# A change to a kernel

A Trainium2 kernel in raw Bass. Each change is traced through the code before it is run; then its result is given, and at the end why.

## The kernel

This version passes the check below. Parts that the changes do not touch are left out, as marked.

~~~python
from contextlib import ExitStack
import concourse.bass as bass
from concourse import mybir
F32 = mybir.dt.float32
BF16 = mybir.dt.bfloat16
ALU = mybir.AluOpType
ACT = mybir.ActivationFunctionType
AX_X = mybir.AxisListType.X
P = 128
B, S, D = 2, 1024, 128
T = B * S
NT = T // P
TB = S // P
CH = 512
NCH = T // CH
# ... lines 16 to 20 left out
H1, KV1, D1 = 8, 4, 128
GQ = H1 // KV1
# ... lines 23 to 31 left out
        self.engine, self.sem, self.n = engine, sem, 0
# ... lines 33 to 38 left out
def normalise(dve, chain, dst, src, work, stat, eps, root_asked, root_given, turn):
    total, square_total, variance, root, inverse = (stat[:, i, :] for i in range(5))
    centred, squares = work
    chain.after(dve.reduce_sum(total, src, AX_X))
    chain.after(dve.scalar_tensor_tensor(out=centred, in0=over_features(total), scalar=-1.0 / D, in1=src,
                                         op0=ALU.mult, op1=ALU.add))
    chain.after(dve.tensor_tensor(squares, centred, centred, ALU.mult))
    chain.after(dve.reduce_sum(square_total, squares, AX_X))
    dve.tensor_scalar(variance, square_total, 1.0 / D, eps, ALU.mult, ALU.add).then_inc(root_asked, 1)
    dve.wait_ge(root_given, turn + 1)
    chain.after(dve.reciprocal(inverse, root))
    chain.after(dve.tensor_tensor(dst, centred, over_features(inverse), ALU.mult))
# ... lines 51 to 53 left out
def transpose_tiles(pe, dst_bank, src, identity, chunk):
    for c in range(CH // P):
        last = pe.transpose(dst_bank[:, c * P:(c + 1) * P], src[:, chunk * (CH // P) + c, :], identity)
    return last
# ... lines 58 to 60 left out
        def sb(name, shape, dt=F32):
            return ctx.enter_context(nc.sbuf_tensor(name, shape, dt))
        def sem(name):
            return ctx.enter_context(nc.semaphore(name))
        normed = sb("l0_normed", [P, NT, D])
        centred = sb("l0_centred", [P, NT, D])
        squares = sb("l0_squares", [P, NT, D])
        normedT = sb("l0_normedT", [P, T])
        stat = sb("l0_stat", [P, 5, NT])
# ... lines 70 to 74 left out
        x_in, w_in = sem("x_in"), sem("w_in")
        dve_step, root_asked, root_given = sem("dve_step"), sem("root_asked"), sem("root_given")
        normed_ready, tr_ready, tr_out = sem("normed_ready"), sem("tr_ready"), sem("tr_out")
        qk_ready, hi_ready, rest_ready = sem("qk_ready"), sem("hi_ready"), sem("rest_ready")
        mid_ready, lo_ready = sem("mid_ready"), sem("lo_ready")
        v_ready, v_out, parts_out = sem("v_ready"), sem("v_out"), sem("parts_out")
# ... lines 81 to 165 left out
    SLOTS = 8
    ctx = ExitStack()
    with ctx:
        def sb(name, shape, dt=F32):
            return ctx.enter_context(nc.sbuf_tensor(name, shape, dt))
        def ps(name, shape):
            return ctx.enter_context(nc.psum_tensor(name, shape, F32))
        def sem(name):
            return ctx.enter_context(nc.semaphore(name))
# ... lines 175 to 177 left out
        probs = sb("probs", [P, SLOTS, S])
        heads = [sb(f"heads{i}", [P, CH]) for i in range(2)]
        inverse = sb("inverse", [P, 2, P // 8])
        maxima = sb("maxima", [P, 2 * TB])
        shift = sb("shift", [2 * TB, 2, P], BF16)
        scores = [ps(f"scores{i}", [P, S]) for i in range(2)]
        summed = ps("summed", [P, CH])
        turned = ps("turned", [P, CH])
        loaded = [sem(f"loaded{i}") for i in range(2)]
        staged, ones_set = sem("staged"), sem("ones_set")
        score_ready, prob_ready = sem("score_ready"), sem("prob_ready")
        prob_free, summed_free = sem("prob_free"), sem("summed_free")
        heads_ready, turned_ready, written, dve_step = sem("heads_ready"), sem("turned_ready"), sem("written"), sem("dve_step")
        plain_ready, max_ready, maxT_ready, shift_ready = sem("plain_ready"), sem("max_ready"), sem("maxT_ready"), sem("shift_ready")
        shift_in = [sem(f"shift_in{i}") for i in range(2)]
# ... lines 193 to 196 left out
                def load(pair, par):
                    for x in range(2):
                        head = bass.ds(pair * (2 * HD0) + x * HD0, HD0)
                        for n, (q_part, k_part) in enumerate(((0, 0), (0, 1), (0, 2), (1, 0), (1, 1), (2, 0))):
                            rows_n = slice(x * SLOT + n * HD0, x * SLOT + (n + 1) * HD0)
                            sp.dma_start(q_stack[par][rows_n, :], q_dram[q_part, head, :]).then_inc(loaded[par], 16)
                            sp.dma_start(k_stack[par][rows_n, :], k_dram[k_part, head, :]).then_inc(loaded[par], 16)
# ... lines 204 to 274 left out
                def score(par, k, x, n):
                    r = x * SLOT
                    for half in range(2):
                        last = pe.matmul(scores[x][:, half * CH:(half + 1) * CH],
                                         k_stack[par][r:r + rows, k * P:(k + 1) * P],
                                         q_stack[par][r:r + rows, half * CH:(half + 1) * CH], start=True, stop=True)
                    last.then_inc(score_ready, 1)
# ... lines 282 to 328 left out
        last = dve.max(out=top[:, tile, :], in_=padded[:, tile, 0:experts])
# ... lines 330 to 332 left out
        last = dve.match_replace(out=marked[:, tile, :], in_to_replace=wanted[:, tile, :],
                                 in_values=padded[:, tile, :], imm_value=HIGH)
# ... lines 335 to 341 left out
def layer0_mixture(nc, t, d):
    NP0 = E0 * F0 // P
    NU = NP0 + 1
    pad = E0 + 8 - K0
    ctx = ExitStack()
    with ctx:
        def sb(name, shape, dt=F32):
            return ctx.enter_context(nc.sbuf_tensor(name, shape, dt))
        def ps(name, shape, dt=F32):
            return ctx.enter_context(nc.psum_tensor(name, shape, dt))
        def sem(name):
            return ctx.enter_context(nc.semaphore(name))
        normed = sb("m0_normed", [P, NT, D])
        centred = sb("m0_centred", [P, NT, D])
        squares = sb("m0_squares", [P, NT, D])
        inT = sb("m0_inT", [P, T])
        stat = sb("m0_stat", [P, 5, NT])
# ... lines 359 to 372 left out
        weight = sb("m0_weight", [P, NT, E0])
# ... lines 374 to 379 left out
        weighed = sb("m0_weighed", [P, NP0, CH])
        outT = sb("m0_outT", [P, CH])
        identity16 = sb("m0_identity16", [P, P], BF16)
        hid_bank = [ps(f"m0_hid{i}", [P, CH]) for i in range(2)]
        wgt_bank = [ps(f"m0_wgt{i}", [P, CH]) for i in range(2)]
        sum_bank, turn_bank = ps("m0_sum", [P, CH]), ps("m0_turn", [P, NT // 4, D])
        gate_bank = ps("m0_gate", [P, NT, E0])
        part_bank = ps("m0_part", [3 * E0, CH], BF16)
        w_in, dve_step, root_asked, root_given = sem("w_in"), sem("dve_step"), sem("root_asked"), sem("root_given")
        low_set, normed_ready, tr_ready, tr_out = sem("low_set"), sem("normed_ready"), sem("tr_ready"), sem("tr_out")
        gate_ready, prob_ready, cast_ready = sem("gate_ready"), sem("prob_ready"), sem("cast_ready")
        parts_ready, partT_ready, partT_out = sem("parts_ready"), sem("partT_ready"), sem("partT_out")
        hid_ready, act_ready, wgt_ready, weighed_ready = sem("hid_ready"), sem("act_ready"), sem("wgt_ready"), sem("weighed_ready")
        sum_ready, out_ready, turn_ready, added = sem("sum_ready"), sem("out_ready"), sem("turn_ready"), sem("added")
        NW = 15
        with nc.Block() as block:
            @block.sync
            def _(sp):
                def load(dst, src):
                    sp.dma_start(dst, src).then_inc(w_in, 16)
# ... lines 400 to 426 left out
            def _(dve):
# ... lines 428 to 456 left out
                with dve.Fori(0, NCH) as c:
# ... lines 458 to 463 left out
                    xs = t.x[:, :, :].rearrange("p t d -> p (t d)")[:, bass.ds(c * CH, CH)]
                    dve.tensor_tensor(xs, turn_bank[:, :, :].rearrange("p t d -> p (t d)"), xs, ALU.add).then_inc(added, 1)
            @block.scalar
            def _(act):
# ... lines 468 to 471 left out
                with act.Fori(0, NCH) as c:
                    for m in range(NU):
                        act.wait_ge(hid_ready, c * NU + (m + 1))
# ... lines 475 to 478 left out
                        act.activation(hidden[:, m, :], hid_bank[m % 2][:, :], ACT.Gelu, bias=b1[:, m:m + 1]).then_inc(act_ready, 1)
                    act.wait_ge(sum_ready, c + 1)
                    act.wait_ge(turn_ready, c)
                    act.activation(outT[:, :], sum_bank[:, :], ACT.Identity, bias=bs2[:, 0:1]).then_inc(out_ready, 1)
            @block.tensor
            def _(pe):
                pe.wait_ge(normed_ready, 1)
                for c in range(NCH):
                    transpose_tiles(pe, (hid_bank + wgt_bank)[c], normed, t.identity[:, :], c).then_inc(tr_ready, 1)
                pe.wait_ge(w_in, 16 * NW)
                pe.wait_ge(tr_out, NCH)
# ... lines 490 to 492 left out
                pe.wait_ge(cast_ready, 2)
# ... lines 494 to 502 left out
                with pe.Fori(0, NCH) as c:
                    cols = bass.ds(c * CH, CH)
                    def up(m):
                        if m < NP0:
                            pe.wait_ge(weighed_ready, c * NP0 + max(m - 1, 0))
                        pe.wait_ge(act_ready, c * NU + max(m - 1, 0))
                        w = w1[:, m, :, :].rearrange("p e f -> p (e f)") if m < NP0 else ws1[:, :]
                        pe.matmul(hid_bank[m % 2][:, :], w, inT[:, cols], start=True, stop=True).then_inc(hid_ready, 1)
                        if m < NP0:
                            pe.matmul(wgt_bank[m % 2][:, :], spread[:, m, :], weightT[:, cols], start=True, stop=True).then_inc(wgt_ready, 1)
                    pe.wait_ge(out_ready, c)
                    up(0)
                    up(1)
                    pe.matmul(sum_bank[:, :], b2x3[:, :], weightT32[:, cols], start=True, stop=False)
                    for m in range(NU):
                        if m + 2 < NU:
                            up(m + 2)
                        if m < NP0:
                            pe.wait_ge(weighed_ready, c * NP0 + (m + 1))
                            pe.matmul(sum_bank[:, :], w2[:, m, :], weighed[:, m, :], start=False, stop=False)
                        else:
                            pe.wait_ge(act_ready, c * NU + NU)
                            pe.matmul(sum_bank[:, :], ws2[:, :], hidden[:, m, :], start=False, stop=True).then_inc(sum_ready, 1)
                    pe.wait_ge(out_ready, c + 1)
                    pe.wait_ge(added, c)
# ... lines 528 to 563 stand in the diff
            return ctx.enter_context(nc.sbuf_tensor(name, shape, dt))
        def ps(name, shape):
            return ctx.enter_context(nc.psum_tensor(name, shape, F32))
        def sem(name):
# ... lines 568 to 574 stand in the diff
        w_o = sb("a1_wo", [P, GQ, D])
        kT = sb("a1_kT", [P, B, S])
# ... lines 577 to 811 stand in the diff
    ctx = ExitStack()
    with ctx:
        def sb(name, shape, dt=F32):
            return ctx.enter_context(nc.sbuf_tensor(name, shape, dt))
        def ps(name, shape, dt=F32):
            return ctx.enter_context(nc.psum_tensor(name, shape, dt))
        def sem(name):
            return ctx.enter_context(nc.semaphore(name))
        normed = sb("m1_normed", [P, NT, D])
        centred = sb("m1_centred", [P, NT, D])
        squares = sb("m1_squares", [P, NT, D])
        inT = sb("m1_inT", [P, T])
        stat = sb("m1_stat", [P, 5, NT])
        scale = sb("m1_scale", [P, D])
# ... lines 826 to 835 left out
        weight = sb("m1_weight", [P, NT, E1])
# ... lines 837 to 841 left out
        identity16 = sb("m1_identity16", [P, P], BF16)
        linear, sigm = sb("m1_linear", [P, 4, CH]), sb("m1_sigm", [P, 4, CH])
        gated, weighed = sb("m1_gated", [P, 4, CH]), sb("m1_weighed", [P, 4, CH])
# ... lines 845 to 847 left out
        sum_bank = [ps(f"m1_sum{i}", [P, CH]) for i in range(NCH)]
        gate_bank = hid_bank[0][:, 0:NT * E1].rearrange("p (t e) -> p t e", e=E1)
        w_in, dve_step, root_asked, root_given = sem("w_in"), sem("dve_step"), sem("root_asked"), sem("root_given")
        low_set, normed_ready, tr_ready, tr_out = sem("low_set"), sem("normed_ready"), sem("tr_ready"), sem("tr_out")
        gate_ready, exp_asked, exp_given, cast_ready = sem("gate_ready"), sem("exp_asked"), sem("exp_given"), sem("cast_ready")
# ... lines 853 to 857 left out
        sum_out, turn_ready, added, stored = sem("sum_out"), sem("turn_ready"), sem("added"), sem("stored")
        NW = 8
        N = 2 * NCH
        with nc.Block() as block:
            @block.sync
            def _(sp):
                def load(dst, src):
                    sp.dma_start(dst, src).then_inc(w_in, 16)
                def load_expert(e, par):
                    sp.dma_start(w1[par][:, :], d["L1_ffn_mlp1_w"][bass.ds(e * P, P), :]).then_inc(expert_in[par], 16)
# ... lines 868 to 881 left out
                for c in range(NCH):
                    sp.wait_ge(added, c + 1)
                    b, first = c // (NCH // B), c % (NCH // B) * CH
# ... lines 885 to 958 left out
            def _(act):
# ... lines 960 to 969 left out
            def _(pe):
# ... lines 971 to 978 left out
                pe.wait_ge(cast_ready, 1)
                pe.wait_ge(parts_ready, 1)
                for c in range(NCH):
                    if c >= 2:
                        pe.wait_ge(partT_out, c - 1)
                    half = wgt_bank[c % 2][0:3 * E1, 0:CH // 2].bitcast(BF16)
# ... lines 985 to 990 left out
                with pe.Fori(0, E1 // 2) as i:
                    def up(n):
                        par, c = divmod(n, NCH)
                        cols = slice(c * CH, (c + 1) * CH)
# ... lines 995 to 998 left out
                        pe.matmul(hid_bank[n % 2][:, :], w1[par][:, :], inT[:, cols], start=True, stop=True).then_inc(hid_ready, 1)
                        pe.wait_ge(weighed_ready, i * N + max(n - 1, 0))
                        pe.matmul(wgt_bank[n % 2][:, :], spread[par][:, :], weightT[:, cols], start=True, stop=True).then_inc(wgt_ready, 1)
# ... lines 1002 to 1010 left out
                for c in range(NCH):
                    pe.wait_ge(sum_out, c + 1)
                    for k in range(4):
                        last = pe.transpose((hid_bank + wgt_bank)[c][:, k * P:(k + 1) * P], outT[:, (4 * c + k) * P:(4 * c + k + 1) * P],
                                            t.identity[:, :])
                    last.then_inc(turn_ready, 1)
def two_layers(nc, d, out):
    t = Tensors()
    ctx = ExitStack()
    with ctx:
        def sb(name, shape, dt=F32):
            return ctx.enter_context(nc.sbuf_tensor(name, shape, dt))
        t.x = sb("x", [P, NT, D])
        t.identity = sb("identity", [P, P])
        t.mask32 = sb("mask32", [P, P])
        t.seen = sb("seen", [P, P])
        t.rope = sb("rope", [P, 4, S])
        t.values0 = sb("values0", [P, B * H0 * TB * HD0])
        t.attn0 = sb("attn0", [P, B * H0 * TB * HD0])
        t.parts_dram = [nc.dram_tensor(f"{name}_parts", (3, B * P, S), BF16, kind="Internal").ap() for name in ("q", "k")]
# ... lines 1031 to 1037 stand in the diff
    f32 = np.float32
    half = (np.arange(0, D1, 2, dtype=f32) / f32(D1)).astype(f32)
    inverse_frequency = (f32(1.0) / np.power(f32(10000.0), half)).astype(f32)
    angle = np.outer(np.arange(S, dtype=f32), inverse_frequency).astype(f32)
    cos, sin = np.cos(angle).T, np.sin(angle).T
    cos, sin = np.concatenate([cos, cos]), np.concatenate([-sin, sin])
    scale = f32(1.0) / np.sqrt(f32(D1))
    rope = np.stack([cos * scale, sin * scale, cos, sin]).astype(f32)
    spread0 = np.zeros((3, E0, E0 * F0 // P, P), f32)
    for e in range(E0):
        m, side = divmod(e, 2)
# ... lines 1049 to 1081 left out
~~~

## The check

Each version is built for the chip and then run in the instruction-level simulator with its race detector on. The run must end, and the outputs must be finite and agree with the reference within bounds. A version can fail by a data race, a semaphore race, a deadlock, NaN or inf, wrong values, a read of memory that it has not written, or a refusal by the build. The simulator fills memory that was never written with NaN and refuses most reads of bytes that still belong to an earlier tile.

## Change 1, to the kernel above

~~~diff
--- before.py
+++ after.py
@@ -528,36 +528,54 @@
                     for k in range(4):
                         last = pe.transpose(turn_bank[:, k, :], outT[:, k * P:(k + 1) * P], t.identity[:, :])
                     last.then_inc(turn_ready, 1)
-NBLK = S // CH
-UNITS = [(b, q) for b in range(B) for q in range(GQ)]
-TILES = [(b, q, blk, j) for b, q in UNITS for blk in range(NBLK) for j in range(4 * blk + 4)]
-NTILE = len(TILES)
-UTILE = NTILE // len(UNITS)
-BLOCKS = [(b, q, blk) for b, q in UNITS for blk in range(NBLK)]
-BLOCK_OF = [BLOCKS.index((b, q, blk)) for b, q, blk, j in TILES]
-LAST_OF = [max(n for n in range(NTILE) if BLOCK_OF[n] == k) for k in range(len(BLOCKS))]
-DIAGONAL = [j >= 4 * blk for _, _, blk, j in TILES]
-SKIPPED = [max(0, j - 4 * blk) * P for _, _, blk, j in TILES]
-NDIAG = sum(DIAGONAL)
-AHEAD = 2
-def attention_order(exact):
-    runs = [range(u * UTILE, (u + 1) * UTILE) for u in range(len(UNITS))] if exact else [range(NTILE)]
-    for unit, run in enumerate(runs):
-        if exact:
-            yield "maxima", unit
-        for i in range(len(run) + AHEAD):
-            if i < len(run):
-                yield "score", run[i]
-            if i >= AHEAD:
-                n = run[i - AHEAD]
-                yield "use", n
-                if n != run[0] and BLOCK_OF[n - 1] != BLOCK_OF[n]:
-                    yield "close", BLOCK_OF[n - 1]
-        yield "close", BLOCK_OF[run[-1]]
-def layer1_attention(nc, t, d, exact):
-    NB, NU = len(BLOCKS), len(UNITS)
-    PSLOT, SSLOT = 8, 4
-    NR, NV = 2 * (1 + GQ) * B, 2 * B
+QB = 4
+BLOCKS = [(b, q, half) for b in range(B) for q in range(GQ) for half in range(TB // QB)]
+NB = len(BLOCKS)
+NS = NB * QB
+TURNS = [(k, j) for k in range(NB) for j in range(QB * (BLOCKS[k][2] + 1))]
+NTURN = len(TURNS)
+TURNED_BY = [sum(1 for k, _ in TURNS if k <= block) for block in range(NB)]
+NPROJ = 2 + 2 * GQ + 2
+NROT = NPROJ - 2
+def attention_order(last):
+    units = []
+    for k in range(NB):
+        width = QB * (BLOCKS[k][2] + 1)
+        ahead = [QB * (k + 1) + c for c in range(QB)] if k + 1 < NB or not last else []
+        scores_at = [0, 0, 1, 2] if width == QB else [0, 1, 3, 5]
+        if k == 0:
+            units = [(1, u) for u in range(NPROJ)]
+        if k == NB // 2:
+            units = [] if last else [(0, u) for u in range(NPROJ)]
+        placed = None
+        for j in range(width + 1):
+            if j < width:
+                yield "turn", (k, j)
+            if placed:
+                yield "place", placed
+                placed = None
+            for n in (n for at, n in zip(scores_at, ahead) if at == j):
+                yield "score", n
+            if j >= 1:
+                yield "use", (k, j - 1)
+            if j == 2 and k:
+                yield "output", k - 1
+            if j == 3 and k:
+                yield "close", k - 1
+            if units and j % 2 and j < width:
+                placed = units.pop(0)
+                yield "project", placed
+        if placed:
+            yield "place", placed
+        yield "take", k
+    yield "output", NB - 1
+    yield "close", NB - 1
+def bank_before(last, step):
+    users = [e for e in attention_order(last) if e[0] in ("project", "output")]
+    i = users.index(step)
+    return users[i - 1] if i else None
+def layer1_attention(nc, t, d):
+    SLOTS = 4
     ctx = ExitStack()
     with ctx:
         def sb(name, shape, dt=F32):
@@ -568,7 +586,6 @@
             return ctx.enter_context(nc.semaphore(name))
         normed = sb("a1_normed", [P, NT, D])
         centred = sb("a1_centred", [P, NT, D])
-        squares = sb("a1_squares", [P, NT, D])
         stat = sb("a1_stat", [P, 5, NT])
         inT = sb("a1_inT", [P, T])
         w_q, w_k, w_v = sb("a1_wq", [P, GQ, D1]), sb("a1_wk", [P, D1]), sb("a1_wv", [P, D1])
@@ -577,235 +594,266 @@
         qT = sb("a1_qT", [P, B, GQ, S])
         v = sb("a1_v", [P, B, TB, D1])
         straight, crossed = sb("a1_straight", [P, 2, CH]), sb("a1_crossed", [P, 2, CH])
-        probs = sb("a1_probs", [P, PSLOT, CH])
-        weight = sb("a1_weight", [P, 2, CH])
+        probs = sb("a1_probs", [P, 2, QB, S])
+        turned = sb("a1_turned", [P, SLOTS, CH])
         headsT = sb("a1_headsT", [P, 2, CH])
-        inverse = sb("a1_inverse", [P, 2, 4])
-        part = sb("a1_part", [P, 2, 4, D])
-        ones = sb("a1_ones", [P, 1])
-        maxima = sb("a1_maxima", [P, TB])
-        shift = sb("a1_shift", [TB, 2, P], BF16)
-        shift_row = sb("a1_shift_row", [2, S], BF16)
-        ones2 = sb("a1_ones2", [2, P], BF16)
+        lowest = sb("a1_lowest", [P, 2 * QB])
+        weight = sb("a1_weight", [P, 4, QB])
+        inverse = sb("a1_inverse", [P, 4, QB])
+        part = sb("a1_part", [P, 2, QB, D])
         mask16, identity16 = sb("a1_mask16", [P, P], BF16), sb("a1_identity16", [P, P], BF16)
-        proj_bank = [ps(f"a1_proj{i}", [P, CH]) for i in range(2)]
-        out_bank, weight_bank = proj_bank
-        scores = ps("a1_scores", [P, SSLOT * CH])
-        sum_bank = [ps(f"a1_sum{i}", [P, CH]) for i in range(2)]
+        scores = [ps(f"a1_scores{i}", [P, S]) for i in range(2)]
+        turn_bank = [ps(f"a1_turn{i}", [P, CH]) for i in range(2)]
+        sum_bank, proj_bank = ps("a1_sum", [P, CH]), ps("a1_proj", [P, CH])
+        first_banks = [proj_bank] + turn_bank
         dve_step, root_asked, root_given = sem("dve_step"), sem("root_asked"), sem("root_given")
         normed_ready, tr_ready, tr_out = sem("normed_ready"), sem("tr_ready"), sem("tr_out")
-        w_in, wo_in, w_used, wo_used, ones_set = sem("w_in"), sem("wo_in"), sem("w_used"), sem("wo_used"), sem("ones_set")
+        w_in, wo_in, cast_ready = sem("w_in"), sem("wo_in"), sem("cast_ready")
         rot_ready, rot_taken, rotated = sem("rot_ready"), sem("rot_taken"), sem("rotated")
         v_ready, v_taken = sem("v_ready"), sem("v_taken")
-        score_ready, prob_ready, masked = sem("score_ready"), sem("prob_ready"), sem("masked")
-        used, weighed = sem("used"), sem("weighed")
-        heads_ready, weight_ready, out_ready, out_taken, added = (sem("heads_ready"), sem("weight_ready"), sem("out_ready"),
-                                                                  sem("out_taken"), sem("added"))
-        plain_ready, max_ready, maxT_ready, shift_ready, shift_in, inverse_ready = (
-            sem("plain_ready"), sem("max_ready"), sem("maxT_ready"), sem("shift_ready"), sem("shift_in"), sem("inverse_ready"))
-        def slot(n):
-            return scores[:, (n % SSLOT) * CH + SKIPPED[n]:(n % SSLOT + 1) * CH]
-        def prob(n):
-            return probs[:, n % PSLOT, SKIPPED[n]:CH]
-        def wait_probs(engine, g, n):
-            if DIAGONAL[n] and not exact:
-                engine.wait_ge(masked, g * NDIAG + sum(DIAGONAL[:n + 1]))
+        score_ready, lowest_ready, prob_ready = sem("score_ready"), sem("lowest_ready"), sem("prob_ready")
+        turn_ready, used = sem("turn_ready"), sem("used")
+        taken = [sem("taken_by_vector"), sem("taken_by_scalar")]
+        heads_ready, out_ready, out_taken, added = sem("heads_ready"), sem("out_ready"), sem("out_taken"), sem("added")
+        inverse_ready = sem("inverse_ready")
+        def from_one(n):
+            return n + 1
+        def place_of(b, u):
+            half = slice(u % 2 * CH, (u % 2 + 1) * CH)
+            if u < 2:
+                return kT[:, b, half]
+            if u < NROT:
+                return qT[:, b, (u - 2) // 2, half]
+            return v[:, b, u % 2 * QB:(u % 2 + 1) * QB, :].rearrange("p t d -> p (t d)")
+        def rotations(g, b, u):
+            return (g * (2 * NROT) + (NROT + u + 1)) if b else (g * (2 * NROT) + (2 * NROT + u + 1))
+        def copies(g, b, u):
+            return (g * 4 + (2 + u - NROT + 1)) if b else (g * 4 + (4 + u - NROT + 1))
+        def project(pe, bank, b, u):
+            if u < NROT:
+                w = w_k[:, :] if u < 2 else w_q[:, (u - 2) // 2, :]
+                first = b * S + u % 2 * CH
+                pe.matmul(bank[:, :], w, inT[:, first:first + CH], start=True, stop=True).then_inc(rot_ready, 1)
             else:
-                engine.wait_ge(prob_ready, g * NTILE + (n + 1))
+                for c in range(QB):
+                    first = b * S + (u % 2 * QB + c) * P
+                    last = pe.matmul(bank[:, c * P:(c + 1) * P], inT[:, first:first + P], w_v[:, :], start=True, stop=True)
+                last.then_inc(v_ready, 1)
+        def rotate(dve, bank, u, r):
+            table, cols = 2 if u < 2 else 0, slice(u % 2 * CH, (u % 2 + 1) * CH)
+            dve.tensor_tensor(straight[:, r % 2, :], bank[:, :], t.rope[:, table, cols], ALU.mult)
+            for half in range(2):
+                to, of = slice(half * 64, half * 64 + 64), slice(64 - half * 64, 128 - half * 64)
+                last = dve.tensor_tensor(crossed[to, r % 2, :], bank[of, :], t.rope[to, table + 1, cols], ALU.mult)
+            last.then_inc(rot_taken, 1)
+        def score(pe, n):
+            k, c = divmod(n, QB)
+            b, q, half = BLOCKS[k % NB]
+            tile = half * QB + c
+            width = (tile + 1) * P
+            for first in range(0, width, CH):
+                cols = min(CH, width - first)
+                pe.matmul(scores[n % 2][:, first:first + cols], qT[:, b, q, tile * P:(tile + 1) * P], kT[:, b, first:first + cols],
+                          start=True, stop=first + cols < width)
+            pe.matmul(scores[n % 2][:, width - P:width], identity16[:, :], mask16[:, :], start=False, stop=True).then_inc(score_ready, 1)
+        def row_width(n):
+            return (BLOCKS[n // QB % NB][2] * QB + n % QB + 1) * P
+        def find_lowest(dve, n):
+            dve.tensor_reduce(out=lowest[:, n % 8:n % 8 + 1], in_=scores[n % 2][:, 0:row_width(n)], op=ALU.max, axis=AX_X,
+                              negate=True).then_inc(lowest_ready, 1)
+        def exponentiate(act, n):
+            k, c = divmod(n, QB)
+            act.activation(probs[:, k % 2, c, 0:row_width(n)], scores[n % 2][:, 0:row_width(n)], ACT.Exp,
+                           bias=lowest[:, n % 8:n % 8 + 1], accum_out=weight[:, k % 4, c:c + 1]).then_inc(prob_ready, 1)
+        def skipped(k, j):
+            return max(0, j - BLOCKS[k][2] * QB) * P
+        def copy_turned(m):
+            k, j = TURNS[m]
+            return turned[:, m % SLOTS, skipped(k, j):CH], turn_bank[m % 2][:, skipped(k, j):CH]
+        def each_head(engine, body):
+            with engine.Fori(0, KV1 - 1) as g:
+                body(g, False)
+            body(KV1 - 1, True)
         with nc.Block() as block:
             @block.sync
             def _(sp):
-                with sp.Fori(0, KV1) as g:
-                    sp.wait_ge(w_used, g)
+                def load(g):
                     sp.dma_start(w_q[:, :, :].rearrange("p q d -> p (q d)"), d["L1_attn_Wq"][:, bass.ds(g * (GQ * D1), GQ * D1)]).then_inc(w_in, 16)
                     sp.dma_start(w_k[:, :], d["L1_attn_Wk"][:, bass.ds(g * D1, D1)]).then_inc(w_in, 16)
                     sp.dma_start(w_v[:, :], d["L1_attn_Wv"][:, bass.ds(g * D1, D1)]).then_inc(w_in, 16)
-                    sp.wait_ge(wo_used, g)
+                def load_out(g):
                     for q in range(GQ):
                         sp.dma_start(w_o[:, q, :], d["L1_attn_Wo"][bass.ds(g * (GQ * D1) + q * D1, D1), :]).then_inc(wo_in, 16)
+                load(0)
+                load_out(0)
+                with sp.Fori(0, KV1 - 1) as g:
+                    sp.wait_ge(v_ready, from_one(g * 4 + 4))
+                    load(g + 1)
+                    sp.wait_ge(out_ready, from_one(g * NB + NB))
+                    load_out(g + 1)
             @block.gpsimd
             def _(pool):
-                pool.memset(ones[:, :], 1.0).then_inc(ones_set, 1)
-                pool.memset(ones2[:, :], 1.0).then_inc(ones_set, 1)
-                pool.tensor_copy(mask16[:, :], t.mask32[:, :]).then_inc(ones_set, 1)
-                pool.tensor_copy(identity16[:, :], t.identity[:, :]).then_inc(ones_set, 1)
-                with pool.Fori(0, KV1) as g:
-                    for r in range(NR):
-                        b, i = divmod(r, NR // B)
-                        dst = (kT[:, b, :] if i < 2 else qT[:, b, (i - 2) // 2, :])[:, (i % 2) * CH:(i % 2 + 1) * CH]
-                        pool.wait_ge(rot_taken, g * NR + (r + 1))
-                        pool.tensor_tensor(dst, straight[:, r % 2, :], crossed[:, r % 2, :], ALU.add).then_inc(rotated, 1)
-                    for what, n in attention_order(exact):
-                        if what == "score" and DIAGONAL[n] and not exact:
-                            pool.wait_ge(prob_ready, g * NTILE + (n + 1))
-                            edge = probs[:, n % PSLOT, SKIPPED[n]:SKIPPED[n] + P]
-                            pool.tensor_tensor(edge, edge, t.seen[:, :], ALU.mult).then_inc(masked, 1)
+                pool.sem_inc(rotated, 1)
+                pool.sem_inc(added, 1)
+                pool.tensor_copy(mask16[:, :], t.mask32[:, :]).then_inc(cast_ready, 1)
+                pool.tensor_copy(identity16[:, :], t.identity[:, :]).then_inc(cast_ready, 1)
+                def add_rotation(b, u, count):
+                    pool.wait_ge(rot_taken, from_one(count))
+                    pool.tensor_tensor(place_of(b, u), straight[:, u % 2, :], crossed[:, u % 2, :], ALU.add).then_inc(rotated, 1)
+                for u in range(NROT):
+                    add_rotation(0, u, u + 1)
+                def body(g, last):
+                    for what, n in attention_order(last):
+                        if what == "place" and n[1] < NROT:
+                            add_rotation(*n, rotations(g, *n))
                         if what == "close":
-                            b, q, blk = BLOCKS[n]
-                            xs = t.x[:, b * TB + blk * 4:b * TB + blk * 4 + 4, :]
-                            pool.wait_ge(out_taken, g * NB + (n + 1))
-                            pool.wait_ge(added, g * NB + n)
+                            b, _, half = BLOCKS[n]
+                            xs = t.x[:, b * TB + half * QB:b * TB + half * QB + QB, :]
+                            pool.wait_ge(out_taken, from_one(g * NB + (n + 1)))
+                            pool.wait_ge(added, from_one(g * NB + n))
                             pool.tensor_tensor(xs, xs, part[:, n % 2, :, :], ALU.add).then_inc(added, 1)
+                each_head(pool, body)
             @block.vector
             def _(dve):
                 chain = Chain(dve, dve_step)
-                normalise(dve, chain, normed[:, :, :], t.x[:, :, :], (centred[:, :, :], squares[:, :, :]), stat, 1e-5,
+                for s in (rot_taken, lowest_ready, taken[0], out_taken, inverse_ready):
+                    dve.sem_inc(s, 1)
+                normalise(dve, chain, normed[:, :, :], t.x[:, :, :], (centred[:, :, :], normed[:, :, :]), stat, 1e-5,
                           root_asked, root_given, 0)
                 dve.engine_nop().then_inc(normed_ready, 1)
                 for c in range(NCH):
                     dve.wait_ge(tr_ready, c + 1)
-                    dve.tensor_copy(inT[:, c * CH:(c + 1) * CH], scores[:, c * CH:(c + 1) * CH]).then_inc(tr_out, 1)
-                with dve.Fori(0, KV1) as g:
-                    for r in range(NR):
-                        b, i = divmod(r, NR // B)
-                        u = b * (NR + NV) // B + i
-                        bank, table = proj_bank[u % 2], 2 if i < 2 else 0
-                        cols = slice((i % 2) * CH, (i % 2 + 1) * CH)
-                        dve.wait_ge(rot_ready, g * NR + (r + 1))
-                        dve.wait_ge(rotated, g * NR + max(r - 1, 0))
-                        dve.tensor_tensor(straight[:, r % 2, :], bank[:, :], t.rope[:, table, cols], ALU.mult)
-                        for half in range(2):
-                            to, of = slice(half * 64, half * 64 + 64), slice(64 - half * 64, 128 - half * 64)
-                            last = dve.tensor_tensor(crossed[to, r % 2, :], bank[of, :], t.rope[to, table + 1, cols], ALU.mult)
-                        last.then_inc(rot_taken, 1)
-                    for what, n in attention_order(exact):
-                        if what == "maxima":
-                            for qt in range(TB):
-                                dve.wait_ge(plain_ready, g * (NU * TB) + (n * TB + qt + 1))
-                                dve.reduce_max(maxima[:, qt:qt + 1], scores[:, (qt % 2) * 2 * CH:(qt % 2) * 2 * CH + (qt + 1) * P],
-                                               AX_X).then_inc(max_ready, 1)
-                            dve.wait_ge(maxT_ready, g * NU + (n + 1))
-                            mT = weight_bank[0:TB, P:2 * P]
-                            dve.tensor_scalar(shift[:, 0, :], mT, -1.0, None, ALU.mult).then_inc(inverse_ready, 1)
-                            dve.wait_ge(inverse_ready, g * (NU + NB) + (n + 2 * n + 1))
-                            dve.scalar_tensor_tensor(out=shift[:, 1, :], in0=mT, scalar=-1.0, in1=shift[:, 0, :],
-                                                     op0=ALU.mult, op1=ALU.subtract).then_inc(shift_ready, 1)
-                        if what == "use":
-                            k = BLOCK_OF[n]
-                            wait_probs(dve, g, n)
-                            dst = weight[:, k % 2, SKIPPED[n]:CH]
-                            if TILES[n][3] == 0:
-                                dve.wait_ge(weight_ready, g * NB + max(k - 1, 0))
-                                dve.tensor_copy(dst, prob(n)).then_inc(weighed, 1)
-                            else:
-                                dve.wait_ge(weighed, g * NTILE + n)
-                                dve.tensor_tensor(dst, dst, prob(n), ALU.add).then_inc(weighed, 1)
+                    dve.tensor_copy(inT[:, c * CH:(c + 1) * CH], scores[c // 2][:, c % 2 * CH:(c % 2 + 1) * CH]).then_inc(tr_out, 1)
+                for u in range(NROT):
+                    dve.wait_ge(rot_ready, from_one(u + 1))
+                    if u >= 2:
+                        dve.wait_ge(rotated, from_one(u - 1))
+                    rotate(dve, first_banks[u % 3], u, u)
+                for n in range(QB):
+                    dve.wait_ge(score_ready, from_one(n + 1))
+                    find_lowest(dve, n)
+                def body(g, last):
+                    for what, n in attention_order(last):
+                        if what == "turn" and TURNS.index(n) % 2 == 0:
+                            m = TURNS.index(n)
+                            dve.wait_ge(turn_ready, from_one(g * NTURN + (m + 1)))
+                            dve.wait_ge(used, from_one(g * NTURN + max(m - SLOTS + 1, 0)))
+                            dve.tensor_copy(*copy_turned(m)).then_inc(taken[0], 1)
+                        if what == "place" and n[1] < NROT:
+                            dve.wait_ge(rot_ready, from_one(rotations(g, *n)))
+                            dve.wait_ge(rotated, from_one(rotations(g, *n) - 2))
+                            rotate(dve, proj_bank, n[1], n[1])
+                        if what == "score":
+                            dve.wait_ge(score_ready, from_one(g * NS + (n + 1)))
+                            find_lowest(dve, n)
                         if what == "close":
-                            dve.wait_ge(weight_ready, g * NB + (n + 1))
-                            dve.reciprocal(inverse[:, n % 2, :], weight_bank[:, 0:4]).then_inc(inverse_ready, 1)
-                            if exact:
-                                dve.wait_ge(inverse_ready, g * (NU + NB) + (n + n // 2 + 2))
-                            else:
-                                dve.wait_ge(inverse_ready, g * NB + (n + 1))
-                            dve.wait_ge(out_ready, g * NB + (n + 1))
-                            dve.wait_ge(added, g * NB + max(n - 1, 0))
-                            dve.tensor_tensor(part[:, n % 2, :, :], out_bank[:, :].rearrange("p (t d) -> p t d", d=D),
-                                              inverse[:, n % 2, :].unsqueeze(2).broadcast_to([P, 4, D]), ALU.mult).then_inc(out_taken, 1)
+                            dve.wait_ge(prob_ready, from_one(g * NS + (QB * n + QB)))
+                            dve.reciprocal(inverse[:, n % 4, :], weight[:, n % 4, :]).then_inc(inverse_ready, 1)
+                            dve.wait_ge(inverse_ready, from_one(g * NB + (n + 1)))
+                            dve.wait_ge(out_ready, from_one(g * NB + (n + 1)))
+                            dve.wait_ge(added, from_one(g * NB + max(n - 1, 0)))
+                            dve.tensor_tensor(part[:, n % 2, :, :], proj_bank[:, :].rearrange("p (t d) -> p t d", d=D),
+                                              inverse[:, n % 4, :].unsqueeze(2).broadcast_to([P, QB, D]), ALU.mult).then_inc(out_taken, 1)
+                each_head(dve, body)
             @block.scalar
             def _(act):
+                for s in (v_taken, prob_ready, taken[1], heads_ready):
+                    act.sem_inc(s, 1)
                 take_root(act, stat, root_asked, root_given, 0)
-                with act.Fori(0, KV1) as g:
-                    for i in range(NV):
-                        u = i // 2 * (NR + NV) // B + NR // B + i % 2
-                        act.wait_ge(v_ready, g * NV + (i + 1))
-                        act.activation(v[:, i // 2, (i % 2) * 4:(i % 2) * 4 + 4, :].rearrange("p t d -> p (t d)"),
-                                       proj_bank[u % 2][:, :], ACT.Copy).then_inc(v_taken, 1)
-                    for what, n in attention_order(exact):
-                        if what == "maxima":
-                            act.wait_ge(shift_ready, g * NU + (n + 1))
-                            for i in range(2):
-                                act.dma_start(shift_row[i:i + 1, :], shift[:, i, :]).then_inc(shift_in, 16)
+                for i in range(2):
+                    act.wait_ge(v_ready, from_one(i + 1))
+                    act.activation(place_of(0, NROT + i), first_banks[(NROT + i) % 3][:, :], ACT.Copy).then_inc(v_taken, 1)
+                for n in range(QB):
+                    act.wait_ge(lowest_ready, from_one(n + 1))
+                    exponentiate(act, n)
+                def body(g, last):
+                    for what, n in attention_order(last):
+                        if what == "turn" and TURNS.index(n) % 2 == 1:
+                            m = TURNS.index(n)
+                            act.wait_ge(turn_ready, from_one(g * NTURN + (m + 1)))
+                            act.wait_ge(used, from_one(g * NTURN + max(m - SLOTS + 1, 0)))
+                            act.activation(*copy_turned(m), ACT.Copy).then_inc(taken[1], 1)
+                        if what == "place" and n[1] >= NROT:
+                            act.wait_ge(v_ready, from_one(copies(g, *n)))
+                            act.activation(place_of(*n), proj_bank[:, :], ACT.Copy).then_inc(v_taken, 1)
                         if what == "score":
-                            act.wait_ge(score_ready, g * NTILE + (n + 1))
-                            act.wait_ge(used, g * NTILE + max(n - PSLOT + 1, 0))
-                            act.wait_ge(weighed, g * NTILE + max(n - PSLOT + 1, 0))
-                            act.activation(prob(n), slot(n), ACT.Exp).then_inc(prob_ready, 1)
-                        if what == "close":
-                            act.wait_ge(used, g * NTILE + (LAST_OF[n] + 1))
-                            act.wait_ge(out_ready, g * NB + max(n - 1, 0))
-                            act.activation(headsT[:, n % 2, :], sum_bank[n % 2][:, :], ACT.Copy).then_inc(heads_ready, 1)
+                            k = n // QB
+                            act.wait_ge(lowest_ready, from_one(g * NS + (n + 1)))
+                            act.wait_ge(turn_ready, from_one(g * NTURN + (TURNED_BY[k - 2] if k >= 2 else 0)))
+                            exponentiate(act, n)
+                        if what == "take":
+                            act.wait_ge(used, from_one(g * NTURN + TURNED_BY[n]))
+                            act.wait_ge(out_ready, from_one(g * NB + max(n - 1, 0)))
+                            act.activation(headsT[:, n % 2, :], sum_bank[:, :], ACT.Copy).then_inc(heads_ready, 1)
+                each_head(act, body)
             @block.tensor
             def _(pe):
+                for s in (rot_ready, v_ready, score_ready, turn_ready, used, out_ready):
+                    pe.sem_inc(s, 1)
                 pe.wait_ge(normed_ready, 1)
                 for c in range(NCH):
-                    transpose_tiles(pe, scores[:, c * CH:(c + 1) * CH], normed, t.identity[:, :], c).then_inc(tr_ready, 1)
+                    transpose_tiles(pe, scores[c // 2][:, c % 2 * CH:(c % 2 + 1) * CH], normed, t.identity[:, :], c).then_inc(tr_ready, 1)
+                pe.wait_ge(w_in, 48)
+                pe.wait_ge(cast_ready, 2)
                 pe.wait_ge(tr_out, NCH)
-                pe.wait_ge(ones_set, 4)
-                with pe.Fori(0, KV1) as g:
-                    pe.wait_ge(w_in, (g + 1) * 48)
-                    pe.wait_ge(out_taken, g * NB)
-                    for b in range(B):
-                        for i in range(2 * (1 + GQ)):
-                            r = b * (NR // B) + i
-                            u = b * (NR + NV) // B + i
-                            if i >= 2:
-                                pe.wait_ge(rot_taken, g * NR + (r - 1))
-                            elif b:
-                                pe.wait_ge(v_taken, g * NV + (i + 1))
-                            w = w_k[:, :] if i < 2 else w_q[:, (i - 2) // 2, :]
-                            pe.matmul(proj_bank[u % 2][:, :], w, inT[:, b * S + (i % 2) * CH:b * S + (i % 2 + 1) * CH],
-                                      start=True, stop=True).then_inc(rot_ready, 1)
-                        for i in range(2):
-                            u = b * (NR + NV) // B + NR // B + i
-                            pe.wait_ge(rot_taken, g * NR + ((b + 1) * (NR // B) - 1 + i))
-                            for k in range(4):
-                                first = b * S + (4 * i + k) * P
-                                last = pe.matmul(proj_bank[u % 2][:, k * P:(k + 1) * P], inT[:, first:first + P], w_v[:, :],
-                                                 start=True, stop=True)
-                            last.then_inc(v_ready, 1)
-                    pe.wait_ge(v_taken, (g + 1) * NV)
-                    pe.nop().then_inc(w_used, 1)
-                    pe.wait_ge(rotated, (g + 1) * NR)
-                    pe.wait_ge(wo_in, (g + 1) * 32)
-                    for what, n in attention_order(exact):
-                        if what == "maxima":
-                            b, q = UNITS[n]
-                            pe.wait_ge(prob_ready, g * NTILE + n * UTILE)
-                            for qt in range(TB):
-                                if qt >= 2:
-                                    pe.wait_ge(max_ready, g * (NU * TB) + (n * TB + qt - 1))
-                                base, width = (qt % 2) * 2 * CH, (qt + 1) * P
-                                for first in range(0, width, CH):
-                                    cols = min(CH, width - first)
-                                    pe.matmul(scores[:, base + first:base + first + cols], qT[:, b, q, qt * P:(qt + 1) * P],
-                                              kT[:, b, first:first + cols], start=True, stop=first + cols < width)
-                                pe.matmul(scores[:, base + width - P:base + width], identity16[:, :], mask16[:, :],
-                                          start=False, stop=True).then_inc(plain_ready, 1)
-                            pe.wait_ge(max_ready, g * (NU * TB) + (n + 1) * TB)
-                            pe.wait_ge(out_taken, g * NB + 2 * n)
-                            pe.transpose(weight_bank[0:TB, P:2 * P], maxima[:, :], t.identity[:, :]).then_inc(maxT_ready, 1)
-                            pe.wait_ge(shift_in, g * (NU * 32) + (n + 1) * 32)
+                for u in range(NPROJ):
+                    if u >= 3:
+                        pe.wait_ge(rot_taken, from_one(u - 2))
+                    project(pe, first_banks[u % 3], 0, u)
+                pe.wait_ge(rotated, from_one(NROT))
+                for n in range(QB):
+                    if n >= 2:
+                        pe.wait_ge(prob_ready, from_one(n - 1))
+                    score(pe, n)
+                pe.wait_ge(rot_taken, from_one(NROT))
+                pe.wait_ge(v_taken, from_one(2))
+                def body(g, last):
+                    for what, n in attention_order(last):
+                        if what in ("project", "output"):
+                            before = bank_before(last, (what, n))
+                            if before is None or before[0] == "output":
+                                pe.wait_ge(out_taken, from_one(g * NB + (before[1] + 1 if before else 0)))
+                            elif before[1][1] < NROT:
+                                pe.wait_ge(rot_taken, from_one(rotations(g, *before[1])))
+                            else:
+                                pe.wait_ge(v_taken, from_one(copies(g, *before[1])))
+                        if what == "project":
+                            if n == (0, 0):
+                                pe.wait_ge(w_in, (g + 2) * 48)
+                            project(pe, proj_bank, *n)
                         if what == "score":
-                            b, q, blk, j = TILES[n]
-                            pe.wait_ge(prob_ready, g * NTILE + max(n - SSLOT + 1, 0))
-                            queries = slice(blk * CH + SKIPPED[n], (blk + 1) * CH)
-                            last = pe.matmul(slot(n), kT[:, b, j * P:(j + 1) * P], qT[:, b, q, queries], start=True, stop=not exact)
-                            if exact:
-                                last = pe.matmul(slot(n), ones2[:, :], shift_row[:, queries], start=False, stop=not DIAGONAL[n])
-                                if DIAGONAL[n]:
-                                    last = pe.matmul(slot(n)[:, 0:P], mask16[:, :], identity16[:, :], start=False, stop=True)
-                            last.then_inc(score_ready, 1)
+                            k = n // QB
+                            if n % QB == 0 and k % (NB // B) == 0:
+                                pe.wait_ge(rotated, from_one(rotations(g, 1 if k < NB else 0, NROT - 1)))
+                            pe.wait_ge(prob_ready, from_one(g * NS + (n - 1)))
+                            score(pe, n)
+                        if what == "turn":
+                            k, j = n
+                            m = TURNS.index(n)
+                            if j == 0:
+                                pe.wait_ge(prob_ready, from_one(g * NS + QB * (k + 1)))
+                            pe.wait_ge(taken[m % 2], from_one(g * (NTURN // 2) + m // 2))
+                            for c in range(skipped(k, j) // P, QB):
+                                last_turn = pe.transpose(turn_bank[m % 2][:, c * P:(c + 1) * P], probs[:, k % 2, c, j * P:(j + 1) * P], t.identity[:, :])
+                            last_turn.then_inc(turn_ready, 1)
                         if what == "use":
-                            b, q, blk, j = TILES[n]
-                            k = BLOCK_OF[n]
-                            wait_probs(pe, g, n)
+                            k, j = n
+                            m = TURNS.index(n)
                             if j == 0:
-                                pe.wait_ge(heads_ready, g * NB + max(k - 1, 0))
-                            pe.matmul(sum_bank[k % 2][:, SKIPPED[n]:CH], v[:, b, j, :], prob(n), start=(j == 0),
-                                      stop=(n == LAST_OF[k])).then_inc(used, 1)
-                        if what == "close":
-                            pe.wait_ge(weighed, g * NTILE + (LAST_OF[n] + 1))
-                            pe.wait_ge(out_taken, g * NB + n)
-                            for c in range(4):
-                                last = pe.matmul(weight_bank[:, c:c + 1], weight[:, n % 2, c * P:(c + 1) * P], ones[:, :], start=True, stop=True)
-                            last.then_inc(weight_ready, 1)
-                            pe.wait_ge(heads_ready, g * NB + (n + 1))
-                            for c in range(4):
-                                last = pe.matmul(out_bank[:, c * P:(c + 1) * P], headsT[:, n % 2, c * P:(c + 1) * P],
-                                                 w_o[:, BLOCKS[n][1], :], start=True, stop=True)
-                            last.then_inc(out_ready, 1)
-                    pe.wait_ge(out_taken, (g + 1) * NB)
-                    pe.nop().then_inc(wo_used, 1)
+                                pe.wait_ge(heads_ready, from_one(g * NB + k))
+                                pe.wait_ge(v_taken, from_one(g * 4 + (2 if k < NB // B else 4)))
+                            pe.wait_ge(taken[m % 2], from_one(g * (NTURN // 2) + (m // 2 + 1)))
+                            pe.matmul(sum_bank[:, skipped(k, j):CH], v[:, BLOCKS[k][0], j, :], turned[:, m % SLOTS, skipped(k, j):CH],
+                                      start=(j == 0), stop=(TURNED_BY[k] == m + 1)).then_inc(used, 1)
+                        if what == "output":
+                            pe.wait_ge(heads_ready, from_one(g * NB + (n + 1)))
+                            if n == 0:
+                                pe.wait_ge(wo_in, (g + 1) * 32)
+                            for c in range(QB):
+                                last_out = pe.matmul(proj_bank[:, c * P:(c + 1) * P], headsT[:, n % 2, c * P:(c + 1) * P],
+                                                     w_o[:, BLOCKS[n][1], :], start=True, stop=True)
+                            last_out.then_inc(out_ready, 1)
+                each_head(pe, body)
 def layer1_mixture(nc, t, d, out):
     pad = E1 + 8 - K1
     SIDE = LIMIT + 1.0
@@ -1031,7 +1079,7 @@
         layer0_project(nc, t, d)
         layer0_attention(nc, t, True)
         layer0_mixture(nc, t, d)
-        layer1_attention(nc, t, d, True)
+        layer1_attention(nc, t, d)
         layer1_mixture(nc, t, d, out)
 def shape_constants():
     import numpy as np
~~~

### Trace

1. Hunks in order.
 - Constants: `QB`, `BLOCKS`, `TURNS`, `attention_order(last)` and `bank_before` replace the tile tables.
 - Buffers: `squares`, `maxima`, `shift`, `shift_row` and `ones` go. `probs` becomes `[P, 2, QB, S]`. `turned`, `lowest` and `weight [P,4,QB]` appear.
 - PSUM: `scores` is two tensors of two banks, plus two `turn_bank`, `sum_bank` and `proj_bank`.
 - Semaphores: most start with one `sem_inc` and are waited through `from_one`.
 - Engines: all five streams are rewritten, with a prologue and a `Fori` of three heads, and all but SP's with a peeled last head.
 - Caller: `exact` is dropped.

2. Constants. TB=8 and QB=4, so NB=8 and NS=32. `TURNS` has 4 entries for a half-0 block and 8 for a half-1 block: 48 in all. `TURNED_BY` = 4,12,16,24,28,36,40,48. NPROJ=8, NROT=6. PSUM use is 2*2+2+1+1 = 8 banks, exactly full. SBUF: `probs` 32 KiB, `qT` 16, `kT`, `v`, `inT`, `normed`, `centred`, `turned` 8 each, the rest about 20, near 116 KiB. The visible persistent tensors do not bring that near the roughly 208 KiB usable.

3. Are all offset semaphores started? Pool starts `rotated`, `added`. Vector starts `rot_taken`, `lowest_ready`, `taken[0]`, `out_taken`, `inverse_ready`. Scalar starts `v_taken`, `prob_ready`, `taken[1]`, `heads_ready`. PE starts `rot_ready`, `v_ready`, `score_ready`, `turn_ready`, `used`, `out_ready`. Every `from_one` wait names one of these, and each is later incremented only by the engine that started it. `w_in`, `wo_in`, `cast_ready`, `tr_*` are waited without an offset and have no start.

4. Normalise now gets `normed` as both `squares` and `dst`. The squares are read by `reduce_sum(square_total, squares, AX_X)` under `chain.after`. The final write reads only `centred` and `inverse`. The alias is harmless.

5. Projection schedule. Units are issued at odd j: k=0 gives 2, k=1 gives 4, k=2 gives 2, so the b=1 units end in block 2. The next head's b=0 units use k=4,5,6. Each is placed one j later, including j=width, where the loop runs to `width + 1`. `rotations`: prologue 1..6, b=1 gives 12g+7..12g+12, the next b=0 gives 12g+13..12g+18. `copies`: prologue 1,2, then 4g+3,4 and 4g+5,6. These match the increments. `straight[:, u % 2]` keeps its parity because NROT is even, and its reuse waits `rotations(g, *n) - 2`.

6. Does a new projection overwrite `kT`, `qT` or `v` still being read? Scores of b=0 end with block 3, issued during k=2. New b=0 writes come from units projected at k=4 or later. Pool's write follows `rot_taken`, after `rot_ready` of a PE matmul behind all those scores. The Trainium skill's TensorE page says matmuls start and complete in program order. `v` of b=0 is last used in k=3 and rewritten after k=6 projections. b=1 is rewritten in the next head, after its uses in k=4..7. Closed.

7. First reads. Score 16 (k=4) waits `rotations(g,1,5)` = 12g+12. Score 32 (k=8) waits `rotations(g,0,5)` = 12g+18. `use` at j=0 waits `v_taken` 4g+2 or 4g+4; the former includes 4(g-1)+6. All match.

8. Weights. SP waits `v_ready` 4g+4, the last b=1 projection of head g, then loads head g+1. PE waits `(g + 2) * 48` before project (0,0). For g=2 that is 192, four loads of 48. `w_o` reload waits `out_ready` 8g+8 and is read after `(g+1)*32`. No later load can fill an earlier count, since it is held behind a PE event past that wait.

9. Prologue banks: `first_banks[u % 3]` puts u=0,3,6 in proj, 1,4,7 in turn0, 2,5 in turn1. The wait at u is `rot_taken` u-2, the count of user u-3. Scalar reads indices 6%3=0 and 7%3=1. PE then waits `rot_taken` 6 and `v_taken` 2 before the body writes turn banks.

10. Score ring. Score n waits `prob_ready` n-1, meaning exponentials 0..n-2, so `scores[n % 2]` is free; exponential n-2 followed the vector reduction of n-2. Exponentials in the looped heads are n=4..35, 32 per head: counts 32g+5..32g+36, continuing at 32(g+1)+5. `lowest[n % 8]` is covered by the same chain. DVE and ACT never read one score bank together, since exponential n follows `lowest_ready` n+1, and the other pair is in other banks.

11. `probs[k % 2]`: the exponential waits `TURNED_BY[k - 2]`. For k=1 it waits 48g, so block 7 of the old head is turned; for k=8 it waits 40, block 6. `weight[k % 4]` at k=8 reuses block 4's columns, whose reciprocal was in `close` 4 at k=5, earlier on DVE than `lowest_ready` for n=32. Closed.

12. Turn ring. 24 turns per parity per head. PE's write to `turn_bank[m % 2]` waits m//2 copies, and the use waits m//2+1. A copy into `turned[m % 4]` waits `used` m-3, or 48g for m<4, which is stronger and already issued. 48 is a multiple of 4, so slots continue. Are skipped columns ever read? Half 1, j=6 skips 256: c=2,3 are transposed, copied and multiplied. Row c has width (4+c+1)*128, 896 for c=2, which includes key tile 6. No unwritten byte is read.

13. Accumulation. j=0 starts over all 512 columns; later partial matmuls add. In scores, width 384 gives one start matmul with the mask added; width 640 starts two separate banks and masks the second. `proj_bank` starts four disjoint column ranges in one bank; each is complete at once, and a cleared bit leaves data alone by the PSUM page of the Trainium skill. `sum_bank` restart waits `heads_ready` 8g+k.

14. Deadlock over `proj_bank`? k=1: PE turns, projects at j=1; at j=2 it turns, uses, then output 0 waits `rot_taken` of that unit. DVE places it right after turn (1,2) without needing output 0. At j=3 project waits `out_taken` 1; DVE close 0 needs output 0, earlier exponentials and `added`, all issued before. `bank_before` for the first project is None, waiting 8g, the old head's last output. In the last head there are no units after k=2, and output predecessors are recomputed with `last`. `take` needs only uses and older outputs. No cycle.

15. Heads and sums. `headsT[n % 2]` waits output n-2; `part[n % 2]` waits `added` n-1; Pool chains its own x updates by `added` 8g+n. Unnormalised output is [query, D], and `weight` holds each query row's sum on the same partition and c. The sign is right: negated maximum as bias. The mask orientation equals the removed maxima pass. Values should agree.

16. Operands: Pool touches only SBUF; DVE and ACT read PSUM; PE writes PSUM with fp32. The signatures of `sem_inc` and `accum_out` are not printed, so they stay a small doubt.

17. Weighing: no fault was found. The riskiest new access is the early overwrite of b=0 keys, queries and values by the next head inside block 4 onward, closed for keys and queries by `pe.wait_ge(rotated, from_one(rotations(g, 1 if k < NB else 0, NROT - 1)))` for readers and by PE order before `rot_ready` for writers, and for values by `v_taken` for readers and by PE order before `v_ready` for writers. The forecast is a pass.

Verdict before the run: it passes the check (chance of passing: 84 in 100).

### Result

The version passed the check.

## Why change 1 passed

A near version deadlocked:

~~~text
DeadlockException: Deadlock detected!
simulate(): machine quiescent with 12 timeline(s) still parked — deadlock:
  Core 0: PE waits for DVE, DVE waits for PE.
  The program has branches, so an instruction said to be still to come may never run.
  Core 0: PE is stuck at I-3577 (Matmult, kernel.py:637): out_taken (Sem180) is 4 and must be >= 5. DVE I-2014 (TensorTensor, kernel.py:756) adds 1 on each pass of its loop, and DVE is stuck in that loop at I-2164; 15 more instructions would add to it.
[cut]
~~~

From that version to this one:

~~~diff
--- before.py
+++ after.py
@@ -539,5 +539,5 @@
 NROT = NPROJ - 2
 def attention_order(last):
-    step, units = 0, []
+    units = []
     for k in range(NB):
         width = QB * (BLOCKS[k][2] + 1)
@@ -563,6 +563,5 @@
             if j == 3 and k:
                 yield "close", k - 1
-            step += 1
-            if units and step % 2 and j < width:
+            if units and j % 2 and j < width:
                 placed = units.pop(0)
                 yield "project", placed
~~~

The easiest place to break is the single `proj_bank`, shared by `output` and `project`. Every engine stream but SP's walks `attention_order`, and the code places a projection one `j` later, before that iteration's `close`.

The near version chose projection times with a running `step`. Each block makes 5 or 9 passes, both odd, so the parity drifts. Block 4 starts at step 29 and projects at j=0 and j=2. At j=2 PE issues `output` 3, then the project of (0, 1) waits `out_taken` for count 4, which is 5 with the starting increment. DVE reaches `place` (0, 1) at j=3 and waits `rot_ready` from that matmul, ahead of `close` 3, the only source of the missing `out_taken`. The message agrees: 4, must be >= 5, PE and DVE waiting on each other. That DVE's stuck wait is this `rot_ready` is likely; the message does not name it.

With `if units and j % 2 and j < width`, projections fall only on odd j. The one at j=1 is placed at j=2 before output. The one at j=3 follows `close` in the order, and its own place comes at j=4. The rule comes from the code: no placement by DVE may stand before a close that its own projection waits for.

The trace in hindsight. The forecast was right. Step 14 decided it: it followed j=1, 2 and 3 in block 1, saw the placement come before `output` 0, and saw that `close` 0 does not need the projection issued after it. It traced only that block by hand; block 4, where the near version stopped, follows the same odd-j rule from step 5. Step 17 named another access as the riskiest, the overwrite of b=0 data.

The result settles the doubt of step 16 over `sem_inc` and `accum_out`: the build took both. Step 2's space estimate rested partly on tensors whose sizes are not printed, and the build accepted that too. The simulator pass says nothing about the chip.

To carry over. When several engines walk one generated schedule and share a bank, check for each block width and parity that no consumer's wait on a producer stands before the release which that producer waits for.
